# A change to a kernel

A Trainium2 kernel in Tile for eight cores. Each change is traced through the code before it is run; then its result is given, and at the end why.

## The inputs

From the reference program:

~~~python
kernel_name = 'mk_xattn_ffn_d1_seqx_r4_635667'
~~~

The reference program's inputs, by name, type and shape, before any split over the cores:

~~~text
x: bfloat16 [2, 1024, 256]
ctx_1024: bfloat16 [2, 64, 256]
L0_xattn_Wq: bfloat16 [256, 256]
L0_xattn_bq: bfloat16 [256]
L0_xattn_Wk: bfloat16 [256, 256]
L0_xattn_bk: bfloat16 [256]
L0_xattn_Wv: bfloat16 [256, 256]
L0_xattn_bv: bfloat16 [256]
L0_ffn_Wq: bfloat16 [256, 512]
L0_ffn_Wkv: bfloat16 [256, 1024]
L0_ffn_Ws: bfloat16 [256, 8]
L0_ffn_Wo: bfloat16 [8, 64, 256]
L0_ffn_bo: bfloat16 [8, 256]
~~~

## The kernel

This version passes the check below.

~~~python
import numpy as np
import concourse.bass as bass
from concourse import mybir
from concourse.libnrt import PhysicalAddress
from concourse.masks import make_identity
from concourse.replica_groups import (
    get_dma_mask_from_physical,
    logical_to_physical_core_id,
)
AF = mybir.ActivationFunctionType
ALU = mybir.AluOpType
AX = mybir.AxisListType
BF = mybir.dt.bfloat16
F32 = mybir.dt.float32
POOL = mybir.EngineType.Pool
SP = mybir.EngineType.SP
ENGINES = [mybir.EngineType.PE, mybir.EngineType.Activation, mybir.EngineType.DVE, POOL, SP]
EPS = 1e-5
LOW, HIGH = 1e-25, 1e30
SUMS = 8 * 256
CHIP = [list(range(8))]
PAIRS = 4
VC = 260
def input_shard_spec():
    return {
        "x": ("core_a", ("core_b", "hbm"), None),
        "ctx_1024": ("core_a", None, None),
    }
def _place(arm):
    rank = arm.logical % 8
    base = arm.logical - rank
    return rank, [logical_to_physical_core_id(base + q, arm.node_id_4) for q in range(8)]
class _InOrder:
    def __init__(self, tc, engine):
        self._tc, self._engine = tc, engine
    def __getattr__(self, name):
        call = getattr(self._engine, name)
        return lambda *a, **k: self._tc.keep_in_program_order(call(*a, **k))
def kernel(tc, ins, outs):
    nc = tc.nc
    pe, act, dve, pool = (_InOrder(tc, e) for e in (nc.tensor, nc.scalar, nc.vector, nc.gpsimd))
    out = outs[0]
    with (
        tc.sbuf_pool(name="const", bufs=1) as cp,
        tc.sbuf_pool(name="pt", bufs=4) as ptp,
        tc.psum_pool(name="ps", bufs=1) as pp,
    ):
        def sb(shape, name, dt=BF):
            return cp.tile(shape, dt, name=name)
        ctx = sb([64, 256], "ctx")
        x_sb = sb([128, 2, 256], "x_sb")
        wq = sb([128, 2, 256], "wq")
        wk = sb([128, 2, 256], "wk")
        wv = sb([128, 2, 256], "wv")
        bq = sb([128, 2], "bq")
        bv = sb([1, 256], "bv")
        wqf = sb([128, 2, 512], "wqf")
        wkvf = sb([128, 2, 1024], "wkvf")
        ws = sb([128, 2, 8], "ws")
        wo = sb([128, 4, 256], "wo")
        bo = sb([128, 256], "bo")
        pool.memset(bo[:], 0.0)
        for dst, src in (
            (wk, ins["L0_xattn_Wk"][:, :].rearrange("(k p) c -> p k c", p=128)),
            (ctx, ins["ctx_1024"][0]),
            (x_sb, ins["x"][0].rearrange("(p j) c -> p j c", j=2)),
            (wq, ins["L0_xattn_Wq"][:, :].rearrange("(k p) c -> p k c", p=128)),
            (wv, ins["L0_xattn_Wv"][:, :].rearrange("(k p) c -> p k c", p=128)),
            (bq, ins["L0_xattn_bq"][:].rearrange("(k p) -> p k", p=128)),
            (bv, ins["L0_xattn_bv"][:].unsqueeze(0)),
            (wkvf, ins["L0_ffn_Wkv"][:, :].rearrange("(k p) d -> p k d", p=128)),
            (wqf, ins["L0_ffn_Wq"][:, :].rearrange("(k p) d -> p k d", p=128)),
            (ws, ins["L0_ffn_Ws"][:, :].rearrange("(k p) h -> p k h", p=128)),
            (wo, ins["L0_ffn_Wo"][:, :, :].flatten().rearrange("(g p e) -> p g e", p=128, e=256)),
            (bo[0:8], ins["L0_ffn_bo"][:, :]),
        ):
            nc.sync.dma_start(out=dst if isinstance(dst, bass.AP) else dst[:], in_=src)
        eps = sb([128, 1], "eps", F32)
        dve.memset(eps[:], EPS)
        warm = sb([128, 1], "warm")
        act.preload_act_table_set("natural_log_exp_and_others")
        act.activation(warm[:], eps[:], AF.Ln)
        ones = sb([128, 128], "ones")
        dve.memset(ones[:], 1.0)
        ident = sb([128, 128], "ident")
        make_identity(nc, ident[:])
        qT = [sb([128, PAIRS, 128], f"qT{j}") for j in range(2)]
        ko = [sb([128, PAIRS, 128], f"ko{j}") for j in range(2)]
        vo = [sb([128, 2 * VC], f"vo{j}") for j in range(2)]
        kr = [sb([128, 3, PAIRS * 128], f"kr{j}") for j in range(2)]
        vr = [sb([128, 3, 2 * VC], f"vr{j}") for j in range(2)]
        for j in range(2):
            pool.memset(vo[j][:].rearrange("p (b e) -> p b e", e=65)[:, :, 64:65], 1.0)
        every = [sb([128, 8, 256], f"every{j}") for j in range(2)]
        again = [sb([128, 8, 256], f"again{j}") for j in range(2)]
        n_own = sb([1, 16], "n_own", F32)
        n_all = sb([1, 8, 16], "n_all", F32)
        pool.memset(n_own[:], 0.0)
        identf = sb([128, 128], "identf", F32)
        pool.tensor_copy(identf[:], ident[:])
        def ps_s(shape, name, dt=F32):
            return pp.tile(shape, dt, name=name, tag="s", bufs=2)
        def ps_a(i, shape, name, dt=F32):
            return pp.tile(shape, dt, name=name, tag=f"a{i}")
        def ptr(out_ap, in_ap, n=128):
            pe.transpose(out_ap, in_ap, ident[:n, :n])
        def keep_warm(dump, n):
            for _ in range(n):
                pe.matmul(dump, ones[:], ones[:], start=True, stop=True, skip_group_check=True)
        kc_ps = ps_a(3, [128, 512], "kc_ps")
        keep_warm(kc_ps[:, 384:512], 18)
        wkT = sb([128, 2, 256], "wkT")
        wkT_ps = [ps_a(c, [128, 256], f"wkT_ps{c}", BF) for c in range(2)]
        for c in range(2):
            for k in range(2):
                ptr(wkT_ps[c][:, k * 128:(k + 1) * 128], wk[:, k, c * 128:(c + 1) * 128])
        ctxT_ps = ps_a(2, [128, 2, 64], "ctxT_ps", BF)
        for c in range(2):
            ptr(ctxT_ps[:, c], ctx[:, c * 128:(c + 1) * 128], 64)
        act.copy(wkT[:, 0], wkT_ps[0][:])
        dve.tensor_copy(wkT[:, 1], wkT_ps[1][:])
        ctxT = sb([128, 2, 64], "ctxT")
        dve.tensor_copy(ctxT[:], ctxT_ps[:])
        xT_ps = ps_s([128, 2, 256], "xT_ps", BF)
        xT = sb([128, 2, 256], "xT")
        def turn_x(j):
            cols = slice(j * 128, (j + 1) * 128)
            for c in range(2):
                ptr(xT_ps[:, c, cols], x_sb[:, j, c * 128:(c + 1) * 128])
        keep_warm(kc_ps[:, 384:512], 2)
        turn_x(0)
        wqs = sb([128, 2], "wqs", F32)
        wqsb = sb([128, 2, 2], "wqsb")
        junk = sb([128, 256], "junk")
        for k in range(2):
            act.activation(junk[:], wq[:, k], AF.Copy, accum_out=wqs[:, k:k + 1])
        pool.tensor_copy(wqsb[:, 0], wqs[:])
        pool.tensor_tensor(wqsb[:, 1], wqs[:], wqsb[:, 0], op=ALU.subtract)
        st = [sb([128, 6], f"st{i}", F32) for i in range(4)]
        mv = sb([128, 4, 2], "mv", F32)
        rst = [sb([128, n], f"rs{i}", F32) for i, n in enumerate((2, 1, 1))]
        rs = [rst[0][:, 0:1], rst[0][:, 1:2], rst[1][:], rst[2][:]]
        def inverse_std(t, i, n):
            act.activation(t, mv[:, i:i + n, 1], AF.Ln, bias=eps[:])
            act.activation(t, t, AF.Exp, scale=-0.5)
        for j in range(2):
            dve.bn_stats(st[j][:], x_sb[:, j])
        kcv = kc_ps[:, 0:128].rearrange("p (m s) -> p m s", m=2)
        for m in range(2):
            for k in range(2):
                pe.matmul(kcv[:, m], wkT[:, k, m * 128:(m + 1) * 128], ctxT[:, k], start=(k == 0), stop=(k == 1))
        kc = sb([128, 2, 2, 64], "kc")
        dve.tensor_copy(kc[:, 0], kcv)
        for j in range(2):
            dve.bn_aggr(mv[:, j], st[j][:])
        dve.tensor_tensor(kc[:, 1], kcv, kc[:, 0], op=ALU.subtract)
        turn_x(1)
        act.copy(xT[:], xT_ps[:])
        inverse_std(rst[0][:], 0, 2)
        wvT_ps = ps_s([128, 2, 256], "wvT_ps", BF)
        for k in range(2):
            for c in range(2):
                ptr(wvT_ps[:, c, k * 128:(k + 1) * 128], wv[:, k, c * 128:(c + 1) * 128])
        wvT = sb([128, 2, 256], "wvT")
        m_ps = ps_a(0, [128, 2, 64], "m_ps")
        for half in range(2):
            for m in range(2):
                for k in range(2):
                    pe.matmul(m_ps[:, m], wq[:, k, m * 128:(m + 1) * 128], kc[:, half, k], start=(half + m + k == 0), stop=(half + k == 2), skip_group_check=True)
        bqk_ps = ps_a(1, [128, 2, 64], "bqk_ps")
        for half in range(2):
            for k in range(2):
                pe.matmul(bqk_ps[:, 0], bq[:, k:k + 1].to_broadcast([128, 128]), kc[:, half, k], start=(half + k == 0), stop=(half + k == 2), skip_group_check=True)
        for a, b in ((0, 0), (1, 0), (0, 1)):
            for k in range(2):
                pe.matmul(bqk_ps[:, 1], wqsb[:, a, k:k + 1].to_broadcast([128, 128]), kc[:, b, k], start=False, stop=(b + k == 2), skip_group_check=True)
        m_sb = sb([128, 2, 2, 64], "m_sb")
        dve.tensor_copy(m_sb[:, 0], m_ps[:])
        dve.tensor_tensor(m_sb[:, 1], m_ps[:], m_sb[:, 0], op=ALU.subtract)
        bqk = sb([128, 64], "bqk", F32)
        act.copy(bqk[:], bqk_ps[:, 0])
        act.copy(wvT[:], wvT_ps[:])
        nm = sb([128, 2], "nm", F32)
        t0 = sb([128, 2, 64], "t0", F32)
        dve.scalar_tensor_tensor(nm[:], mv[:, 0:2, 0], -1.0, rst[0][:], op0=ALU.mult, op1=ALU.mult)
        for j in range(2):
            dve.scalar_tensor_tensor(t0[:, j], bqk_ps[:, 1], nm[:, j:j + 1], bqk[:], op0=ALU.mult, op1=ALU.add)
        vc_ps = ps_a(2, [128, 512], "vc_ps")
        vc = sb([64, 2, 256], "vc")
        t1 = sb([128, 2, 64], "t1", F32)
        nmax = sb([128, 2], "nmax", F32)
        pc = sb([128, 2, 64], "pc")
        pcs = sb([128, 2], "pcs", F32)
        pcr = sb([128, 2], "pcr", F32)
        pcT = sb([64, 2, 128], "pcT")
        x1 = sb([128, 2, 256], "x1", F32)
        x1b = sb([128, 2, 2, 256], "x1b")
        h2 = sb([128, 2, 256], "h2")
        h2T = [sb([128, 2, 128], f"h2T{j}") for j in range(2)]
        mu2 = [mv[:, 2 + j, 0:1] for j in range(2)]
        sc_ps = [ps_a(3 - 3 * j, [128, 64], f"sc_ps{j}") for j in range(2)]
        for j in range(2):
            for half in range(2):
                for k in range(2):
                    pe.matmul(sc_ps[j][:], xT[:, k, j * 128:(j + 1) * 128], m_sb[:, half, k], start=(half + k == 0), stop=(half + k == 2))
        for k in range(2):
            pe.matmul(vc_ps[:64, 0:256], ctxT[:, k], wvT[:, k], start=(k == 0), stop=False)
        pe.matmul(vc_ps[:64, 0:256], ones[0:1, 0:64], bv[:], start=False, stop=True)
        for j in range(2):
            dve.scalar_tensor_tensor(t1[:, j], sc_ps[j][:], rs[j], t0[:, j], op0=ALU.mult, op1=ALU.add)
            dve.tensor_reduce(nmax[:, j:j + 1], t1[:, j], axis=AX.X, op=ALU.max, negate=True)
            act.activation(pc[:, j], t1[:, j], AF.Exp, bias=nmax[:, j:j + 1], accum_out=pcs[:, j:j + 1])
            if j == 0:
                act.copy(vc[:, 0], vc_ps[:64, 0:256])
        dump = ps_a(1, [128, 512], "dump")
        wsm_ps = dump[:, 128:136]
        for k in range(2):
            pe.matmul(wsm_ps, ones[:], ws[:, k], start=(k == 0), stop=(k == 1))
        wsf = sb([128, 2, 8], "wsf", F32)
        keep_warm(dump[:, 384:512], 8)
        pcT_ps = [dump[0:64, 0:64].bitcast(BF), ps_s([64, 128], "pcT_ps1", BF)[:]]
        for j in range(2):
            ptr(pcT_ps[j], pc[:, j])
        dve.tensor_copy(pcT[:, 0], pcT_ps[0])
        dve.tensor_tensor(vc[:, 1], vc_ps[:64, 0:256], vc[:, 0], op=ALU.subtract)
        act.copy(pcT[:, 1], pcT_ps[1])
        for j in range(2):
            dve.reciprocal(pcr[:, j:j + 1], pcs[:, j:j + 1])
        dve.scalar_tensor_tensor(wsf[:], wsm_ps.unsqueeze(1).to_broadcast([128, 2, 8]), -1.0 / 256, ws[:], op0=ALU.mult, op1=ALU.add)
        av_ps = [ps_a(2 + j, [128, 256], f"av_ps{j}") for j in range(2)]
        for j in range(2):
            for half in range(2):
                pe.matmul(av_ps[j][:], pcT[:, j], vc[:, half], start=(half == 0), stop=(half == 1))
        keep_warm(dump[:, 384:512], 6)
        x1T = sb([128, 2, 2, 128], "x1T", F32)
        x1T_ps = [ps_a(0, [128, 2, 128], "x1T_ps0"), ps_s([128, 2, 128], "x1T_ps1")]
        def residual(j):
            dve.scalar_tensor_tensor(x1[:, j], av_ps[j][:], pcr[:, j:j + 1], x_sb[:, j], op0=ALU.mult, op1=ALU.add)
        def moments(j):
            dve.bn_stats(st[2 + j][:], x1[:, j])
            dve.bn_aggr(mv[:, 2 + j], st[2 + j][:])
        def turn_x1(j):
            for c in range(2):
                pe.transpose(x1T_ps[j][:, c], x1[:, j, c * 128:(c + 1) * 128], identf[:])
        z = sb([128, 2, 8], "z", F32)
        ez = sb([128, 2, 8], "ez", F32)
        def logits(j, bank):
            z_ps = ps_a(bank, [128, 8], f"z_ps{j}")
            for k in range(2):
                pe.matmul(z_ps[:], x1T[:, j, k], wsf[:, k], start=(k == 0), stop=(k == 1))
            return z_ps
        def scale(j, z_ps):
            dve.tensor_scalar(z[:, j], z_ps[:], rs[2 + j], None, op0=ALU.mult)
        def turn_h2(j):
            h2T_ps = ps_s([128, 2, 128], f"h2T_ps{j}", BF) if j else ps_a(1, [128, 2, 128], f"h2T_ps{j}", BF)
            for c in range(2):
                ptr(h2T_ps[:, c], h2[:, j, c * 128:(c + 1) * 128])
            dve.tensor_copy(h2T[j][:], h2T_ps[:])
        def project(bank, w, out, j, half, copy):
            ps = bank if isinstance(bank, bass.AP) else ps_a(bank, [128, 2, 128], f"p_ps{bank}")[:]
            for i in range(2):
                for k in range(2):
                    p = 2 * half + i
                    pe.matmul(ps[:, i], w[:, k, p * 128:(p + 1) * 128], h2T[j][:, k], start=(i + k == 0), stop=(k == 1), skip_group_check=True)
            copy(out[j][:, 2 * half:2 * half + 2], ps)
        def project_v(j, g):
            ps = ps_a(1 + g, [128, 256], f"v_ps{j}{g}")
            for k in range(2):
                pe.matmul(ps[:], h2T[j][:, k], wkvf[:, k, 512 + 256 * g:768 + 256 * g], start=(k == 0), stop=(k == 1))
            dve.tensor_copy(vo[j][:, g * VC:(g + 1) * VC].rearrange("p (b e) -> p b e", e=65)[:, :, 0:64], ps[:].rearrange("p (b e) -> p b e", e=64))
        def normalize(j):
            dve.tensor_scalar(h2[:, j], x1[:, j], mu2[j], rs[2 + j], op0=ALU.subtract, op1=ALU.mult)
        residual(0)
        moments(0)
        turn_x1(0)
        keep_warm(dump[:, 384:512], 5)
        inverse_std(rst[1][:], 2, 1)
        act.copy(x1T[:, 0], x1T_ps[0][:])
        residual(1)
        turn_x1(1)
        act.copy(x1T[:, 1], x1T_ps[1][:])
        keep_warm(dump[:, 384:512], 4)
        dve.bn_stats(st[3][:], x1[:, 1])
        normalize(0)
        dve.bn_aggr(mv[:, 3], st[3][:])
        turn_h2(0)
        inverse_std(rst[2][:], 3, 1)
        z_ps = logits(0, 2)
        normalize(1)
        scale(0, z_ps)
        k_ps = ps_s([128, 2, 128], "k_ps")
        project(1, wkvf, ko, 0, 0, act.copy)
        project(k_ps[:], wkvf, ko, 0, 1, act.copy)
        turn_h2(1)
        project(0, wqf, qT, 0, 0, dve.tensor_copy)
        project(3, wqf, qT, 0, 1, act.copy)
        project(1, wkvf, ko, 1, 0, act.copy)
        project(2, wkvf, ko, 1, 1, dve.tensor_copy)
        units = []
        def own(t, j, pairs):
            units.extend((p, ko[t][:, p], vo[t][:], j) for p in pairs)
        def remote(t, j, pairs, peers=range(3)):
            units.extend((p, kr[t][:, x, p * 128:(p + 1) * 128], vr[t][:, x], j) for p in pairs for x in peers)
        own(0, 0, range(PAIRS))
        own(1, 0, range(PAIRS))
        for pairs in ((0, 1), (2, 3)):
            own(0, 1, pairs)
            own(1, 1, pairs)
        remote(0, 0, range(PAIRS))
        remote(0, 1, range(2))
        remote(0, 1, (2,), range(2))
        remote(1, 0, (3, 0, 1, 2))
        remote(0, 1, (2,), (2,))
        remote(1, 1, range(3))
        remote(0, 1, (3,))
        remote(1, 1, (3,))
        last = {(u[0], u[3]): i for i, u in enumerate(units)}
        groups = [range(i, i + 4) for i in range(0, len(units), 4)]
        s_of, e_of = {}, {}
        def scores(i):
            s = s_of[i] = ps_s([128, 2, 4, 128], "s")
            for n, u in enumerate(groups[i]):
                p, k, v, j = units[u]
                for h in range(2):
                    r = slice(h * 64, (h + 1) * 64)
                    pe.matmul(s[:, h, n], k[r], qT[j][r, p], start=True, stop=True)
        def exps(i):
            e = e_of[i] = ptp.tile([128, 2, 4, 128], BF, name="e")
            act.activation(e[:], s_of.pop(i)[:], AF.Exp, scale=0.125)
        acc = [None] * 3
        opened = set()
        def acc_of(p, j):
            return acc[j][:, p] if p < 3 else acc[2][:, j]
        def values(i):
            e = e_of.pop(i)
            for n, u in enumerate(groups[i]):
                p, k, v, j = units[u]
                va = v[:, p * 130:(p + 1) * 130].rearrange("p (h e) -> p h e", h=2)
                bank = j if p < 3 else 2
                for h in range(2):
                    pe.matmul(acc_of(p, j)[:, h], e[:, h, n], va[:, h], start=bank not in opened, stop=(u == last[p, j]), skip_group_check=True)
                    opened.add(bank)
        hs = sb([128, 2, 8], "hs", F32)
        hsb = sb([128, 2, 8], "hsb")
        hsT = sb([128, 2, 128], "hsT")
        pool.memset(hsT[:], 0.0)
        def head_scores():
            sg = sb([128, 2, 8], "sg", F32)
            dve.tensor_scalar(ez[:], ez[:], 1.0, None, op0=ALU.add)
            dve.reciprocal(sg[:], ez[:])
            top = sb([128, 2, 8], "top", F32)
            rest = sb([128, 2, 8], "rest", F32)
            for j in range(2):
                dve.max(top[:, j], sg[:, j])
            dve.memset(top[:, :, 3:8], 2.0)
            for j in range(2):
                dve.match_replace(out=rest[:, j], in_to_replace=top[:, j], in_values=sg[:, j], imm_value=-1.0)
            dve.scalar_tensor_tensor(hs[:], rest[:], 0.0, sg[:], op0=ALU.is_lt, op1=ALU.mult)
            dve.tensor_copy(hsb[:], hs[:])
        def turn_scores():
            hsT_ps = ps_a(1, [8, 2, 128], "hsT_ps", BF)
            for j in range(2):
                ptr(hsT_ps[:, j], hsb[:, j])
            dve.tensor_copy(hsT[0:8], hsT_ps[:])
        cnt = sb([128, 2, 2], "cnt", F32)
        onesf = sb([128, 1], "onesf", F32)
        pool.memset(onesf[:], 1.0)
        def count(n_ps, cols, first=True, final=True):
            for i, col in enumerate(cols):
                pe.matmul(n_ps, col, onesf[:], start=(first and i == 0), stop=(final and i == len(cols) - 1), skip_group_check=True)
        q_s = sb([128, 128], "q_s")
        k_s = sb([128, 8, 128], "k_s")
        v_s = sb([128, 8, 130], "v_s")
        h_s = sb([128, 2], "h_s", F32)
        w_s = sb([128, 256], "w_s")
        s_sb = sb([128, 1024], "slow_s", F32)
        e_sb = sb([128, 1024], "slow_e")
        eT = sb([128, 8, 128], "slow_eT")
        st_s = sb([128, 3], "slow_st", F32)
        o_s = sb([128, 2, 64], "slow_o")
        oT_s = sb([128, 128], "slow_oT")
        y_s = sb([128, 256], "slow_y", F32)
        def slow(j):
            open_s = ps_a(3, [128, 256], f"open_s{j}")
            pe.matmul(open_s[:], hsT[:, j], bo[:], start=True, stop=True)
            dve.tensor_tensor(y_s[:], open_s[:], x1[:, j], op=ALU.add)
            with tc.For_i(0, PAIRS) as p:
                pool.tensor_copy(q_s[:].unsqueeze(1), qT[j][:, bass.ds(p, 1)])
                pool.tensor_copy(h_s[:], hs[:, j, bass.ds(p * 2, 2)])
                pool.tensor_copy(w_s[:].unsqueeze(1), wo[:, bass.ds(p, 1)])
                for t in range(2):
                    pool.tensor_copy(k_s[:, t:t + 1], ko[t][:, bass.ds(p, 1)])
                    pool.tensor_copy(v_s[:, t], vo[t][:, bass.ds(p * 130, 130)])
                    pool.tensor_copy(k_s[:, 2 + 3 * t:5 + 3 * t], kr[t][:, :, bass.ds(p * 128, 128)])
                    pool.tensor_copy(v_s[:, 2 + 3 * t:5 + 3 * t], vr[t][:, :, bass.ds(p * 130, 130)])
                for h in range(2):
                    r = slice(h * 64, (h + 1) * 64)
                    for c in range(2):
                        sl_ps = ps_a(1, [128, 512], f"sl_ps{j}{h}{c}")
                        pe.matmul(sl_ps[:], q_s[r], k_s[r, c * 4:(c + 1) * 4], start=True, stop=True)
                        dve.tensor_copy(s_sb[:, c * 512:(c + 1) * 512], sl_ps[:])
                    dve.tensor_reduce(st_s[:, 0:1], s_sb[:], axis=AX.X, op=ALU.max)
                    dve.tensor_scalar(st_s[:, 0:1], st_s[:, 0:1], -0.125, None, op0=ALU.mult)
                    act.activation(e_sb[:], s_sb[:], AF.Exp, bias=st_s[:, 0:1], scale=0.125, accum_out=st_s[:, 1:2])
                    eT_ps = ps_a(1, [128, 8, 128], f"eT_ps{j}{h}", BF)
                    for i in range(8):
                        ptr(eT_ps[:, i], e_sb[:, i * 128:(i + 1) * 128])
                    dve.tensor_copy(eT[:], eT_ps[:])
                    so_ps = ps_a(3, [128, 64], f"so_ps{j}{h}")
                    for i in range(8):
                        pe.matmul(so_ps[:], eT[:, i], v_s[:, i, h * 65:h * 65 + 64], start=(i == 0), stop=(i == 7))
                    dve.reciprocal(st_s[:, 2:3], st_s[:, 1:2])
                    dve.tensor_tensor(st_s[:, 2:3], st_s[:, 2:3], h_s[:, h:h + 1], op=ALU.mult)
                    dve.tensor_scalar(o_s[:, h], so_ps[:], st_s[:, 2:3], None, op0=ALU.mult)
                oT_ps = ps_a(1, [128, 128], f"oT_ps{j}", BF)
                ptr(oT_ps[:], o_s[:].rearrange("p h e -> p (h e)"))
                dve.tensor_copy(oT_s[:], oT_ps[:])
                sy_ps = ps_a(3, [128, 256], f"sy_ps{j}")
                pe.matmul(sy_ps[:], oT_s[:], w_s[:], start=True, stop=True)
                dve.tensor_tensor(y_s[:], sy_ps[:], y_s[:], op=ALU.add)
            dve.tensor_copy(y[j][:], y_s[:])
        o2 = [sb([128, PAIRS, 2, 64], f"o2{j}") for j in range(2)]
        o2T = [sb([128, PAIRS, 128], f"o2T{j}") for j in range(2)]
        y = [sb([128, 256], f"y{j}") for j in range(2)]
        def weigh(j, p, n=1):
            a = acc[j][:, p:p + n] if p < 3 else acc[2][:, j:j + 1]
            ok = sb([128, 2, n, 2], f"ok{j}{p}", F32)
            hw = hs[:, j, 2 * p:2 * (p + n)].rearrange("p (n h) -> p n h", h=2)
            w = sb([128, n, 2], f"w{j}{p}", F32)
            dve.reciprocal(w[:], a[:, :, :, 64])
            dve.tensor_scalar(ok[:, 0], a[:, :, :, 64], LOW, None, op0=ALU.is_gt)
            dve.tensor_tensor(w[:], w[:], hw, op=ALU.mult)
            dve.tensor_tensor(o2[j][:, p:p + n], a[:, :, :, 0:64], w[:].unsqueeze(3).to_broadcast([128, n, 2, 64]), op=ALU.mult)
            dve.scalar_tensor_tensor(ok[:, 1], a[:, :, :, 64], HIGH, ok[:, 0], op0=ALU.is_lt, op1=ALU.mult, accum_out=cnt[:, j, p // 3:p // 3 + 1])
        def turn(j, p, n=1, copy=dve.tensor_copy):
            o2T_ps = ps_a(2 if p == 3 else 1, [128, n, 128], f"o2T_ps{j}{p}", BF)
            for i in range(n):
                ptr(o2T_ps[:, i], o2[j][:, p + i].rearrange("p h e -> p (h e)"))
            copy(o2T[j][:, p:p + n], o2T_ps[:])
        y_ps = [None, None]
        def open_y(j):
            if j == 0:
                y_ps[0] = ps_a(3, [128, 256], "y_ps0")[:]
                pe.matmul(y_ps[0], hsT[:, 0], bo[:], start=True, stop=False, skip_group_check=True)
                return
            y_ps[1] = [ps_s([128, 128], "y_ps10"), ps_a(3, [128, 128], "y_ps11")]
            for c in range(2):
                cols = slice(c * 128, (c + 1) * 128)
                pe.matmul(y_ps[1][c][:], hsT[:, 1], bo[:, cols], start=True, stop=False, skip_group_check=True)
                for i in range(2):
                    pe.matmul(y_ps[1][c][:], ident[:], x1b[:, i, 1, cols], start=False, stop=False, skip_group_check=True)
        def project_y(j, p):
            if j == 0:
                pe.matmul(y_ps[0], o2T[0][:, p], wo[:, p], start=False, stop=(p == PAIRS - 1), skip_group_check=True)
                return
            for c in range(2):
                pe.matmul(y_ps[1][c][:], o2T[1][:, p], wo[:, p, c * 128:(c + 1) * 128], start=False, stop=(p == PAIRS - 1), skip_group_check=True)
        def add_up(j):
            if j == 0:
                dve.tensor_tensor(y[0][:], y_ps[0], x1[:, 0], op=ALU.add)
                return
            act.copy(y[1][:, 0:128], y_ps[1][0][:])
            dve.tensor_copy(y[1][:, 128:256], y_ps[1][1][:])
        def send(cc, j, dst, parts, sems):
            for arm in tc.SwitchCoreId([POOL], n=256):
                r, phys = _place(arm)
                for part, sem in zip(parts, sems):
                    if r:
                        cc.remote_dma_fused([
                            bass.RemoteDMATransfer(
                                dma_engine_mask=get_dma_mask_from_physical(phys[r], phys[0]),
                                srcs=[y[j][part]],
                                dsts=[bass.Dst(dst[part, r, :], rid=arm.pa.rid, pnc=PhysicalAddress.from_phys(phys[0]).pnc, write_sem=sem.sem)],
                            )
                        ])
        rows = out[:, :, :].flatten().rearrange("(r p j f) -> j p r f", r=8, p=128, j=2)
        def store(cc, j, src, parts, sems):
            for part, sem in zip(parts, sems):
                cc.wait_inc(sem, 3 * 16 + 4 * 8, acquire=[src[part]])
                nc.sync.dma_start(out=rows[j, part, 1:8], in_=src[part, 1:8])
        scores(0)
        exps(0)
        project(0, wqf, qT, 1, 0, dve.tensor_copy)
        scores(1)
        project_v(0, 0)
        scores(2)
        project(3, wqf, qT, 1, 1, dve.tensor_copy)
        project_v(0, 1)
        scores(3)
        project_v(1, 0)
        project_v(1, 1)
        pieces = []
        for j in range(2):
            pieces.append((kr[j][:], ko[j][:].rearrange("p g n -> p (g n)")))
            pieces.extend((vr[j][:, :, g * VC:(g + 1) * VC], vo[j][:, g * VC:(g + 1) * VC]) for g in range(2))
        with tc.collective(replica_groups=CHIP, shared_outs=[dst for dst, _ in pieces], sems=len(pieces)) as cc:
            for arm in tc.SwitchCoreId([POOL], n=256):
                r, phys = _place(arm)
                first = r - r % 4
                mask = 0xFFFF
                for q in range(first, first + 4):
                    mask &= get_dma_mask_from_physical(phys[r], phys[q])
                assert mask == 0xFFFF
                for (dst, src), sem in zip(pieces, cc.sems):
                    dsts = [
                        bass.Dst(
                            dst[:, (r - q) % 4 - 1],
                            rid=arm.pa.rid,
                            pnc=PhysicalAddress.from_phys(phys[q]).pnc,
                            write_sem=sem.sem,
                        )
                        for q in range(first, first + 4)
                        if q != r
                    ]
                    cc.remote_dma_fused([bass.RemoteDMATransfer(dma_engine_mask=mask, srcs=[src], dsts=dsts)])
            for (dst, _), sem in zip(pieces, cc.sems):
                cc.wait_inc(sem, 48, acquire=[dst])
        for j in range(2):
            pool.tensor_copy(x1b[:, 0, j], x1[:, j])
            pool.tensor_tensor(x1b[:, 1, j], x1[:, j], x1b[:, 0, j], op=ALU.subtract)
        n = len(groups)
        assert n == 16
        acc[0] = ps_a(3, [128, 3, 2, 65], "acc0")
        acc[1] = ps_a(2, [128, 3, 2, 65], "acc1")
        acc[2] = ps_a(0, [128, 2, 2, 65], "acc2")
        done = 0
        def values_to(i):
            nonlocal done
            while done < i:
                values(done)
                done += 1
        for i in range(1, 13):
            exps(i)
            if i == 8:
                act.activation(ez[:], z[:], AF.Exp, scale=-1.0)
            if i > 1:
                scores(i + 2)
            if i > 1:
                values_to(i if i < 10 else i + 1)
            if i == 5:
                scale(1, logits(1, 1))
            if i == 8:
                head_scores()
            if i == 9:
                turn_scores()
            if i == 10:
                weigh(0, 3)
            if i == 11:
                weigh(0, 0, 3)
        exps(13)
        scores(15)
        turn(0, 0, 4)
        values_to(14)
        exps(14)
        exps(15)
        values_to(15)
        weigh(1, 0, 3)
        open_y(0)
        for p in range(PAIRS):
            project_y(0, p)
        add_up(0)
        whole = [slice(0, 128)]
        halves = [slice(0, 64), slice(64, 128)]
        shared = [t[:] for t in every + again] + [n_all[:]]
        with tc.collective(replica_groups=CHIP, shared_outs=shared, sems=6, stream="rows") as cc:
            for arm in tc.SwitchCoreId([POOL, SP], n=256):
                if _place(arm)[0] == 0:
                    nc.sync.dma_start(out=rows[0, :, 0], in_=y[0][:])
                    cc.wait_entry_barrier(synchronizes=shared)
                    store(cc, 0, every[0], whole, cc.sems[0:1])
            send(cc, 0, every[0], whole, cc.sems[0:1])
            values_to(16)
            weigh(1, 3)
            turn(1, 0, 3, act.copy)
            open_y(1)
            turn(1, 3)
            for p in range(3):
                project_y(1, p)
            project_y(1, 3)
            n_ps = ps_a(1, [1, 1], "n_ps")
            count(n_ps[:], [cnt[:, j, i:i + 1] for j in range(2) for i in range(2)])
            add_up(1)
            send(cc, 1, every[1], halves, cc.sems[1:3])
            dve.tensor_copy(n_own[:, 0:1], n_ps[:])
            cc.remote_dma_broadcast_einops(n_all[:], n_own[:], remote_sem=cc.sems[3], repeat="R p f -> S p R f")
            for arm in tc.SwitchCoreId([POOL, SP], n=256):
                if _place(arm)[0] == 0:
                    nc.sync.dma_start(out=rows[1, :, 0], in_=y[1][:])
                    store(cc, 1, every[1], halves, cc.sems[1:3])
            cc.wait_inc(cc.sems[3], 16, acquire=[n_all[:]])
            n_sum = sb([1, 1], "n_sum", F32)
            n_int = sb([1, 1], "n_int", mybir.dt.int32)
            dve.tensor_reduce(n_sum[:], n_all[:, :, 0], axis=AX.X, op=ALU.add)
            dve.tensor_copy(n_int[:], n_sum[:])
            n_reg = nc.values_load(n_int[0:1, 0:1], engines=ENGINES, min_val=0, max_val=8 * SUMS)
            with tc.If(n_reg < 8 * SUMS, preferred_fallthrough_block=False):
                for j in range(2):
                    slow(j)
                    send(cc, j, again[j], whole, cc.sems[4 + j:5 + j])
                for arm in tc.SwitchCoreId([POOL, SP], n=256):
                    if _place(arm)[0] == 0:
                        for j in range(2):
                            nc.sync.dma_start(out=rows[j, :, 0], in_=y[j][:])
                            store(cc, j, again[j], whole, cc.sems[4 + j:5 + j])
~~~

## The check

Each version is built for the chip and then run in the instruction-level simulator with its race detector on. The run must end, and the outputs must be finite and agree with the reference within bounds. A version can fail by a data race, a semaphore race, a deadlock, NaN or inf, wrong values, a read of memory that it has not written, or a refusal by the build. The simulator fills memory that was never written with NaN and refuses most reads of bytes that still belong to an earlier tile. Tile gives a tile its slot at its first write; tiles of one tag take their slots in the order in which the code first writes them, while other ready work may be reordered; a deadlock over slots is found when the kernel is built. The race detector takes semaphore waits and drains, with what follows from them, as order. Queue order serves between TensorE's matmuls and transposes, except in the row-tile case below; on another engine it does not order a compute instruction's write after an earlier compute instruction's read, whatever the distance. It also counts as data races, when nothing orders them, two engines on one PSUM bank and 32-partition quadrant, reads included; two matmuls from different row tiles of one tiling mode into one bank and quadrant; and two Pool instructions in which different Q7 cores both read or both write the same 16 partitions, the cores being counted from each operand's start partition. A wait on an engine's compute instruction covers its earlier compute instructions. Most reads of SBUF or PSUM bytes last written under another tensor's name are refused, padding included.

## Change 1, to the kernel above

~~~diff
--- before.py
+++ after.py
@@ -53,12 +53,13 @@
         wk = sb([128, 2, 256], "wk")
         wv = sb([128, 2, 256], "wv")
         bq = sb([128, 2], "bq")
-        bv = sb([1, 256], "bv")
+        bv = sb([128, 256], "bv")
         wqf = sb([128, 2, 512], "wqf")
         wkvf = sb([128, 2, 1024], "wkvf")
         ws = sb([128, 2, 8], "ws")
         wo = sb([128, 4, 256], "wo")
         bo = sb([128, 256], "bo")
+        pool.memset(bv[:], 0.0)
         pool.memset(bo[:], 0.0)
         for dst, src in (
             (wk, ins["L0_xattn_Wk"][:, :].rearrange("(k p) c -> p k c", p=128)),
@@ -67,7 +68,7 @@
             (wq, ins["L0_xattn_Wq"][:, :].rearrange("(k p) c -> p k c", p=128)),
             (wv, ins["L0_xattn_Wv"][:, :].rearrange("(k p) c -> p k c", p=128)),
             (bq, ins["L0_xattn_bq"][:].rearrange("(k p) -> p k", p=128)),
-            (bv, ins["L0_xattn_bv"][:].unsqueeze(0)),
+            (bv[0:1], ins["L0_xattn_bv"][:].unsqueeze(0)),
             (wkvf, ins["L0_ffn_Wkv"][:, :].rearrange("(k p) d -> p k d", p=128)),
             (wqf, ins["L0_ffn_Wq"][:, :].rearrange("(k p) d -> p k d", p=128)),
             (ws, ins["L0_ffn_Ws"][:, :].rearrange("(k p) h -> p k h", p=128)),
@@ -133,7 +134,7 @@
         wqsb = sb([128, 2, 2], "wqsb")
         junk = sb([128, 256], "junk")
         for k in range(2):
-            act.activation(junk[:], wq[:, k], AF.Copy, accum_out=wqs[:, k:k + 1])
+            act.activation(junk[:], wq[:, k], AF.Copy, scale=-1.0, accum_out=wqs[:, k:k + 1])
         pool.tensor_copy(wqsb[:, 0], wqs[:])
         pool.tensor_tensor(wqsb[:, 1], wqs[:], wqsb[:, 0], op=ALU.subtract)
         st = [sb([128, 6], f"st{i}", F32) for i in range(4)]
@@ -155,7 +156,7 @@
             dve.bn_aggr(mv[:, j], st[j][:])
         dve.tensor_tensor(kc[:, 1], kcv, kc[:, 0], op=ALU.subtract)
         turn_x(1)
-        act.copy(xT[:], xT_ps[:])
+        dve.tensor_copy(xT[:], xT_ps[:])
         inverse_std(rst[0][:], 0, 2)
         wvT_ps = ps_s([128, 2, 256], "wvT_ps", BF)
         for k in range(2):
@@ -178,11 +179,11 @@
         dve.tensor_copy(m_sb[:, 0], m_ps[:])
         dve.tensor_tensor(m_sb[:, 1], m_ps[:], m_sb[:, 0], op=ALU.subtract)
         bqk = sb([128, 64], "bqk", F32)
+        act.copy(wvT[:], wvT_ps[:])
         act.copy(bqk[:], bqk_ps[:, 0])
-        act.copy(wvT[:], wvT_ps[:])
         nm = sb([128, 2], "nm", F32)
         t0 = sb([128, 2, 64], "t0", F32)
-        dve.scalar_tensor_tensor(nm[:], mv[:, 0:2, 0], -1.0, rst[0][:], op0=ALU.mult, op1=ALU.mult)
+        pool.tensor_tensor(nm[:], mv[:, 0:2, 0], rst[0][:], op=ALU.mult)
         for j in range(2):
             dve.scalar_tensor_tensor(t0[:, j], bqk_ps[:, 1], nm[:, j:j + 1], bqk[:], op0=ALU.mult, op1=ALU.add)
         vc_ps = ps_a(2, [128, 512], "vc_ps")
@@ -199,38 +200,36 @@
         h2T = [sb([128, 2, 128], f"h2T{j}") for j in range(2)]
         mu2 = [mv[:, 2 + j, 0:1] for j in range(2)]
         sc_ps = [ps_a(3 - 3 * j, [128, 64], f"sc_ps{j}") for j in range(2)]
+        pe.matmul(vc_ps[:64, 0:256], ones[:, 0:64], bv[:], start=True, stop=False)
+        for k in range(2):
+            pe.matmul(vc_ps[:64, 0:256], ctxT[:, k], wvT[:, k], start=False, stop=(k == 1))
         for j in range(2):
             for half in range(2):
                 for k in range(2):
                     pe.matmul(sc_ps[j][:], xT[:, k, j * 128:(j + 1) * 128], m_sb[:, half, k], start=(half + k == 0), stop=(half + k == 2))
-        for k in range(2):
-            pe.matmul(vc_ps[:64, 0:256], ctxT[:, k], wvT[:, k], start=(k == 0), stop=False)
-        pe.matmul(vc_ps[:64, 0:256], ones[0:1, 0:64], bv[:], start=False, stop=True)
+        act.copy(vc[:, 0], vc_ps[:64, 0:256])
         for j in range(2):
             dve.scalar_tensor_tensor(t1[:, j], sc_ps[j][:], rs[j], t0[:, j], op0=ALU.mult, op1=ALU.add)
             dve.tensor_reduce(nmax[:, j:j + 1], t1[:, j], axis=AX.X, op=ALU.max, negate=True)
             act.activation(pc[:, j], t1[:, j], AF.Exp, bias=nmax[:, j:j + 1], accum_out=pcs[:, j:j + 1])
-            if j == 0:
-                act.copy(vc[:, 0], vc_ps[:64, 0:256])
+        dve.tensor_tensor(vc[:, 1], vc_ps[:64, 0:256], vc[:, 0], op=ALU.subtract)
         dump = ps_a(1, [128, 512], "dump")
+        keep_warm(dump[:, 384:512], 10)
+        pcT_ps = [dump[0:64, 0:64].bitcast(BF), ps_s([64, 128], "pcT_ps1", BF)[:]]
+        for j in range(2):
+            ptr(pcT_ps[j], pc[:, j])
+        dve.tensor_copy(pcT[:, 0], pcT_ps[0])
+        act.copy(pcT[:, 1], pcT_ps[1])
+        for j in range(2):
+            dve.reciprocal(pcr[:, j:j + 1], pcs[:, j:j + 1])
+        av_ps = [ps_a(2 + j, [128, 256], f"av_ps{j}") for j in range(2)]
+        for j in range(2):
+            for half in range(2):
+                pe.matmul(av_ps[j][:], pcT[:, j], vc[:, half], start=(half == 0), stop=(half == 1))
         wsm_ps = dump[:, 128:136]
         for k in range(2):
-            pe.matmul(wsm_ps, ones[:], ws[:, k], start=(k == 0), stop=(k == 1))
+            pe.matmul(wsm_ps, ones[:], ws[:, k], start=(k == 0), stop=(k == 1), skip_group_check=True)
         wsf = sb([128, 2, 8], "wsf", F32)
-        keep_warm(dump[:, 384:512], 8)
-        pcT_ps = [dump[0:64, 0:64].bitcast(BF), ps_s([64, 128], "pcT_ps1", BF)[:]]
-        for j in range(2):
-            ptr(pcT_ps[j], pc[:, j])
-        dve.tensor_copy(pcT[:, 0], pcT_ps[0])
-        dve.tensor_tensor(vc[:, 1], vc_ps[:64, 0:256], vc[:, 0], op=ALU.subtract)
-        act.copy(pcT[:, 1], pcT_ps[1])
-        for j in range(2):
-            dve.reciprocal(pcr[:, j:j + 1], pcs[:, j:j + 1])
-        dve.scalar_tensor_tensor(wsf[:], wsm_ps.unsqueeze(1).to_broadcast([128, 2, 8]), -1.0 / 256, ws[:], op0=ALU.mult, op1=ALU.add)
-        av_ps = [ps_a(2 + j, [128, 256], f"av_ps{j}") for j in range(2)]
-        for j in range(2):
-            for half in range(2):
-                pe.matmul(av_ps[j][:], pcT[:, j], vc[:, half], start=(half == 0), stop=(half == 1))
         keep_warm(dump[:, 384:512], 6)
         x1T = sb([128, 2, 2, 128], "x1T", F32)
         x1T_ps = [ps_a(0, [128, 2, 128], "x1T_ps0"), ps_s([128, 2, 128], "x1T_ps1")]
@@ -284,6 +283,7 @@
         normalize(0)
         dve.bn_aggr(mv[:, 3], st[3][:])
         turn_h2(0)
+        dve.scalar_tensor_tensor(wsf[:], wsm_ps.unsqueeze(1).to_broadcast([128, 2, 8]), -1.0 / 256, ws[:], op0=ALU.mult, op1=ALU.add)
         inverse_std(rst[2][:], 3, 1)
         z_ps = logits(0, 2)
         normalize(1)
~~~

### Trace

1. Hunks in the diff's order.
   - `bv` grows from [1,256] to [128,256] bf16, gets a Pool memset, and its load goes to `bv[0:1]`.
   - The `wqs` activations gain `scale=-1.0`.
   - The `xT` copy out of `xT_ps` (tag "s") moves from ScalarE to VectorE.
   - The `wvT` and `bqk` copies on ScalarE swap places.
   - `nm` becomes a Pool multiply without the -1.0.
   - In `vc_ps` (tag a2) the bias matmul comes first, over K=128, and the group precedes `sc_ps` (a3, a0). The `vc[:, 0]` copy and the `vc[:, 1]` subtraction move earlier.
   - In `dump` (tag a1) the warm-up is now 10 matmuls and comes first. The `pcT` and `av_ps` work precedes `wsm_ps` (columns 128:136), which gains `skip_group_check`.
   - The `wsf` computation, the only reader of `wsm_ps`, moves to after `turn_h2(0)`.

2. `bv`. `pool.memset(bv[:], 0.0)` writes partitions 0–127, then the DMA writes row 0. Are all 128 rows written before the matmul reads them? The memset covers rows 1–127 and the DMA row 0, both under the name `bv`, and Tile tracks the write after write and the read. `bv[0:1]` is passed as an AP just as `bo[0:8]` is, and the loop's `isinstance` test accepts it. Growth is 0 bytes per partition, since a one-partition tile already reserves its bytes on every partition. The product `ones[:, 0:64]` transposed times `bv` sums 127 zero rows and one bias row, so each of 64 output rows holds the bias. Closed.

3. Signs. `wqs` is now minus the row sum, and `wqsb[:, 0]` and `wqsb[:, 1]` are its high part and remainder, so both are negated. Every matmul into `bqk_ps[:, 1]` uses a `wqsb` operand, so that column block is negated too. `nm` was -mean*rstd and is now mean*rstd. In `t0 = bqk_ps[:, 1] * nm + bqk` the two negations cancel. Does anything else read `wqs`, `wqsb` or `nm`? The code shows no further reader. An ACTIVATE computes func(scale * in + bias), as the Trainium skill states on the ScalarE page, and its accumulator adds the results, so the accumulated value is negated. Closed.

4. `pool.tensor_tensor(nm[:], mv[:, 0:2, 0], rst[0][:], op=ALU.mult)`: is each operand legal on Pool? `nm`, `mv` and `rst[0]` are SBUF F32 tiles of [128,2], so no PSUM operand appears. All start at partition 0, so core k serves the same 16 partitions in this and the neighbouring Pool instructions. `mv[:, 0:2]` comes from `bn_aggr` and `rst[0]` from `inverse_std(rst[0][:], 0, 2)`, both earlier in the code. Closed.

5. `dve.tensor_copy(xT[:], xT_ps[:])` follows the `kc[:, 1]` subtraction on VectorE and needs `turn_x(1)`, which is earlier in PE order. Could it wait on something behind it on VectorE? `turn_x(1)` needs only `x_sb` and `ident`; no. `wvT_ps` takes the second "s" slot. The swapped ScalarE copies need PE work that is already behind neither of them: `wvT_ps` transposes and the `bqk_ps` matmuls both precede. VectorE's `t0` needs `bqk`, which ScalarE reaches without waiting for `t0`. Closed.

6. `vc_ps` group. The bias matmul has `start=True`, then `ctxT[:, 0]`/`wvT[:, 0]` with start False, then k=1 with `stop`. No other matmul writes bank a2 in between. The a2 slot's earlier tile `ctxT_ps` has one reader, the `ctxT` copy, which is far earlier. `act.copy(vc[:, 0], ...)` needs only this group. `dve.tensor_tensor(vc[:, 1], ...)` follows both j trips of `t1` and `nmax` on VectorE and needs `vc[:, 0]`; that read after write also keeps the two readers of the bank apart. `pc[:, j]` on ScalarE needs `nmax`, which precedes the subtraction. `av_ps0` (a2) then waits for `vc_ps`'s readers, all of which are earlier on their queues. Closed.

7. `dump` contents. Does a later `start` spoil `wsm`? Its two matmuls are adjacent in PE order, start then accumulate, with nothing between. The `keep_warm` matmuls that follow, 6, 5 and 4 of them, write columns 384:512 and clear bits over the bank. The Trainium skill says on its PSUM page that `first_mm` clears bits and not data, so columns 128:136 keep their sum. The `pcT_ps[0]` transposes hit columns 0:64 before that. Values in `dump` stand.

8. Lifetime of `dump`. `dump = ps_a(1, [128, 512], "dump")` uses tag "a1", and `ps_a` passes no `bufs`, so the pool's `bufs=1` holds: one slot. Its accessors now are the `keep_warm` calls, the `pcT` pair, the `wsm` matmuls, and the relocated
   `dve.scalar_tensor_tensor(wsf[:], wsm_ps.unsqueeze(1)...)`.
   A slot is released when all accessors of its tile are finished, so the `wsf` read must finish before any other a1 tile gets the slot.

9. Which tile takes a1 next? The statements after `dump`'s last matmul run `dve.bn_stats(st[3][:], ...)`, `normalize(0)`, `dve.bn_aggr(mv[:, 3], ...)`, `turn_h2(0)`, then the `wsf` line. Inside `turn_h2`:
   `h2T_ps = ps_s(...) if j else ps_a(1, [128, 2, 128], f"h2T_ps{j}", BF)`.
   With j=0 the condition is false, so `h2T_ps0` is an a1 tile. Its first write is `ptr(h2T_ps[:, 0], h2[:, 0, 0:128])` on PE, and it needs the slot that `dump` holds. `turn_h2` ends with `dve.tensor_copy(h2T[j][:], h2T_ps[:])`.

10. Could the scheduler hoist the `wsf` read above that copy? `dve` is `_InOrder(tc, nc.vector)`, and each call is wrapped in `keep_in_program_order`. The `h2T[0]` copy is issued on VectorE before `wsf`, so `wsf` must follow it. The chain is then:
    - the `h2T_ps0` transposes wait for the a1 slot, held by `dump`;
    - `dump` is freed only after the `wsf` read;
    - the `wsf` read stands behind the `h2T[0]` copy on VectorE;
    - the `h2T[0]` copy waits for the `h2T_ps0` transposes.
    Nothing in the chain depends on timing or on data. Before the change, the `wsf` line stood ahead of `residual(0)` on VectorE, so the slot could be freed first. The cycle is real.

11. Remaining uses. `logits(0, 2)` reads `wsf` after its new place, so that read is in order for values, but it is never reached. The later a1 tiles `p_ps1` and `v_ps` come behind the same blocked slot. The collectives, semaphores and stores are unaltered.

12. Weighing. The sign change, the widened `bv` and the reordered `vc` group keep the values and operands legal. The one fault is the moved `wsf` line: a one-slot tag whose old tile has a reader queued behind the consumer of the new tile. It is certain on every schedule, and since slot deadlocks are found at build time it precedes any run. The forecast is a deadlock over slot a1 between `dump` and `h2T_ps0`.

Verdict before the run: it deadlocks (chance of passing: 3 in 100).

### Result

The version deadlocked.

~~~text
concourse.bass_interp.DeadlockException: Deadlock detected!
Tile h2T_ps0_365 (needed by I-366, InstMatmult from kernel.py::38) is waiting for a slot of tag 'a1' of pool 'ps' (bufs=1); all of that tag's slots are held by dump_303.
If the tiles on a line above must be live at the same time, raise bufs= for their tag or give some of them another tag.
Core 0, ins I-367, InstMatmult from kernel.py::38 deadlocked waiting for instruction I-366, InstMatmult from kernel.py::38 to start in instruction I-367
Core 0, ins I-368, InstTensorCopy from kernel.py::38 deadlocked waiting for instruction I-366, InstMatmult from kernel.py::38 to complete in instruction I-368
Core 0, ins I-376, InstTensorScalarPtr from kernel.py::38 deadlocked waiting for instruction I-374, InstMatmult 
~~~

## Trying a fix

Step 10 of the trace already found this fault. The message's `h2T_ps0_365` is the tile whose transpose, I-366, waits for the one slot of tag 'a1', and `dump_303` is its holder; I-368 is the `h2T[0]` copy, ahead of the `wsf` read on VectorE.

~~~diff
--- before.py
+++ after.py
@@ -283,6 +283,6 @@
         normalize(0)
         dve.bn_aggr(mv[:, 3], st[3][:])
+        dve.scalar_tensor_tensor(wsf[:], wsm_ps.unsqueeze(1).to_broadcast([128, 2, 8]), -1.0 / 256, ws[:], op0=ALU.mult, op1=ALU.add)
         turn_h2(0)
-        dve.scalar_tensor_tensor(wsf[:], wsm_ps.unsqueeze(1).to_broadcast([128, 2, 8]), -1.0 / 256, ws[:], op0=ALU.mult, op1=ALU.add)
         inverse_std(rst[2][:], 3, 1)
         z_ps = logits(0, 2)
~~~

The `wsf` read now precedes the `h2T[0]` copy on VectorE and needs only `dump` matmuls that PE issues before the `h2T_ps0` transposes, so `dump` can free its slot. It still precedes `logits(0, 2)`, and columns 128:136 survive the warm-up matmuls. The new wait of the transposes on `wsf` closes no cycle. The remaining risk is a fault in the sign change or the Pool multiply that the deadlock hid; both traced clean. Chance of passing: 91 in 100.

The patched version passed the check.

The passing run confirms that the slot cycle is gone; the patched version was not run on a chip. The patch cures the fault. It gives up only the late place of the `wsf` read. Right after the `wsm` matmuls, ahead of `residual(0)`, would also serve. The forecast's "needs only `dump` matmuls" leaves out `ws`, and its "new wait" is not new: in the failing version the transposes already waited for `wsf`.

## Why change 1 failed

A one-slot tag hands its slot on only when the last accessor of the old tile has finished, so on an engine kept in program order that accessor may not stand behind an instruction that waits, directly or through other instructions, for the next tile. The rule comes from the code, with `bufs=1` and `_InOrder`, and from the message, which leaves the `wsf` read to the code. Before the change, that line stood ahead of `residual(0)`, and so ahead of the `h2T[0]` copy.

On a chip. The build stops while the instructions are being ordered, so no program exists and nothing reaches a chip.

The trace in hindsight. The forecast of a deadlock was right. Steps 8 to 10 decided it, and they hold.

Step 11 is false in "The later a1 tiles `p_ps1` and `v_ps`": `project_v` uses `ps_a(1 + g, ...)`, so of its tiles only `v_ps00` and `v_ps10` are `a1`, while `v_ps01` and `v_ps11` are `a2`. The verdict does not rest on it. Step 4 is false in calling `mv` a tile of [128,2]: `mv` is [128, 4, 2], and only the operand `mv[:, 0:2, 0]` is [128,2]. Step 7 speaks of `pcT_ps[0]` transposes, but only the one with j=0 writes it.

The deadlocked build never ran, so it could not test the values in steps 2 to 7. The patched version keeps the sign change, the widened `bv`, the Pool `nm` and the reordered `vc_ps` group, and it passed the check with them together; none was tested alone. The trace named no second fault, and the run showed none.

To carry over. When the last read of a tile in a one-slot tag is moved later on an engine kept in program order, find the next tile of that tag. Check that no instruction that waits for the new tile, directly or through another engine, stands ahead of the moved read on that engine.
